# Expert token transposes in feed_forward moved from the tensor engine to DMA transposes of 16-bit halves, with the list selection and sync-queue order rearranged

A Trainium2 kernel in raw Bass, reviewed for correctness before it was run.

## The reference

~~~python
import numpy as np
import jax
import jax.numpy as jnp
def _softmax(x, axis=-1):
    return jax.nn.softmax(x, axis=axis)
def _gelu(x):
    return jax.nn.gelu(x, approximate=True)
def _silu(x):
    return jax.nn.silu(x)
def _sigmoid(x):
    return jax.nn.sigmoid(x)
def _layernorm(x, axis=-1, eps=1e-05):
    m = jnp.mean(x, axis=axis, keepdims=True)
    v = jnp.var(x, axis=axis, keepdims=True)
    return (x - m) / jnp.sqrt(v + eps)
def _scatter_add(tgt, idx, src, axis=0):
    return tgt.at[idx].add(src)
def _segment_sum(src, seg, n):
    return jax.ops.segment_sum(src, seg, n)
kernel_name = 'mk_seq_preln_d1_jaxref_r4_dba53b'
def setup_inputs(seed: int=0):
    np.random.seed(seed)
    _w = jnp.asarray
    def _L0_attn_setup():
        import jax, jax.numpy as jnp
        import numpy as np
        H = 256
        NH = 16
        HD = H // NH
        def rotate_half(x):
            x1, x2 = jnp.split(x, 2, axis=-1)
            return jnp.concatenate((-x2, x1), axis=-1)
        def apply_rope(q, k, cos, sin):
            q = q.astype(jnp.bfloat16)
            k = k.astype(jnp.bfloat16)
            cos = cos.astype(jnp.bfloat16)[None, None]
            sin = sin.astype(jnp.bfloat16)[None, None]
            n_prefix = q.shape[-2] - cos.shape[-2]
            q_pre, q_pat = jnp.split(q, [n_prefix], axis=-2)
            k_pre, k_pat = jnp.split(k, [n_prefix], axis=-2)
            q_pat = q_pat * cos + rotate_half(q_pat) * sin
            k_pat = k_pat * cos + rotate_half(k_pat) * sin
            q = jnp.concatenate([q_pre, q_pat], axis=-2).astype(jnp.float32)
            k = jnp.concatenate([k_pre, k_pat], axis=-2).astype(jnp.float32)
            return (q, k)
        key = jax.random.key(seed)
        ks = jax.random.split(key, 12)
        B, T, P = (16, 1029, 256)
        s = 1.0 / np.sqrt(H)
        return {'hidden_states': jax.random.normal(ks[0], (B, T, H), dtype=jnp.float32), 'cos': jax.random.uniform(ks[1], (P, HD), dtype=jnp.float32, minval=-1.0, maxval=1.0), 'sin': jax.random.uniform(ks[2], (P, HD), dtype=jnp.float32, minval=-1.0, maxval=1.0), 'wq': jax.random.normal(ks[3], (H, H), dtype=jnp.float32) * s, 'bq': jax.random.normal(ks[4], (H,), dtype=jnp.float32) * 0.01, 'wk': jax.random.normal(ks[5], (H, H), dtype=jnp.float32) * s, 'wv': jax.random.normal(ks[6], (H, H), dtype=jnp.float32) * s, 'bv': jax.random.normal(ks[7], (H,), dtype=jnp.float32) * 0.01, 'wo': jax.random.normal(ks[8], (H, H), dtype=jnp.float32) * s, 'bo': jax.random.normal(ks[9], (H,), dtype=jnp.float32) * 0.01}
    _L0_attn_in = _L0_attn_setup()
    def _L0_ffn_setup():
        import jax, jax.numpy as jnp
        import numpy as np
        B, S, D = (4, 1024, 256)
        E, F_EXP = (16, 512)
        F_C = 2.0
        F_SH = 512
        key = jax.random.key(seed)
        ks = jax.random.split(key, 8)
        s = 0.02
        return {'hidden_states': jax.random.normal(ks[0], (B, S, D), jnp.float32), 'gate_w': jax.random.normal(ks[1], (E, D), jnp.float32) * s, 'Wg': jax.random.normal(ks[2], (E, F_EXP, D), jnp.float32) * s, 'Wu': jax.random.normal(ks[3], (E, F_EXP, D), jnp.float32) * s, 'Wd': jax.random.normal(ks[4], (E, D, F_EXP), jnp.float32) * s, 'Ws_g': jax.random.normal(ks[5], (F_SH, D), jnp.float32) * s, 'Ws_u': jax.random.normal(ks[6], (F_SH, D), jnp.float32) * s, 'Ws_d': jax.random.normal(ks[7], (D, F_SH), jnp.float32) * s}
    _L0_ffn_in = _L0_ffn_setup()
    _d = {'L0_attn_hidden_states': _L0_attn_in['hidden_states'], 'L0_attn_cos': _L0_attn_in['cos'], 'L0_attn_sin': _L0_attn_in['sin'], 'L0_attn_wq': _L0_attn_in['wq'], 'L0_attn_bq': _L0_attn_in['bq'], 'L0_attn_wk': _L0_attn_in['wk'], 'L0_attn_wv': _L0_attn_in['wv'], 'L0_attn_bv': _L0_attn_in['bv'], 'L0_attn_wo': _L0_attn_in['wo'], 'L0_attn_bo': _L0_attn_in['bo'], 'L0_ffn_gate_w': _L0_ffn_in['gate_w'], 'L0_ffn_Wg': _L0_ffn_in['Wg'], 'L0_ffn_Wu': _L0_ffn_in['Wu'], 'L0_ffn_Wd': _L0_ffn_in['Wd'], 'L0_ffn_Ws_g': _L0_ffn_in['Ws_g'], 'L0_ffn_Ws_u': _L0_ffn_in['Ws_u'], 'L0_ffn_Ws_d': _L0_ffn_in['Ws_d']}
    _x0 = _d['L0_attn_hidden_states']
    _d['L0_attn_hidden_states'] = jax.random.normal(jax.random.fold_in(jax.random.key(seed), 1), (8, 1024, 256), dtype=_x0.dtype)
    del _x0
    return _d
def reference(L0_attn_hidden_states, L0_attn_cos, L0_attn_sin, L0_attn_wq, L0_attn_bq, L0_attn_wk, L0_attn_wv, L0_attn_bv, L0_attn_wo, L0_attn_bo, L0_ffn_gate_w, L0_ffn_Wg, L0_ffn_Wu, L0_ffn_Wd, L0_ffn_Ws_g, L0_ffn_Ws_u, L0_ffn_Ws_d):
    def _L0_attn_ref(hidden_states, cos, sin, wq, bq, wk, wv, bv, wo, bo):
        import jax, jax.numpy as jnp
        import numpy as np
        H = 256
        NH = 16
        HD = H // NH
        def rotate_half(x):
            x1, x2 = jnp.split(x, 2, axis=-1)
            return jnp.concatenate((-x2, x1), axis=-1)
        def apply_rope(q, k, cos, sin):
            q = q.astype(jnp.bfloat16)
            k = k.astype(jnp.bfloat16)
            cos = cos.astype(jnp.bfloat16)[None, None]
            sin = sin.astype(jnp.bfloat16)[None, None]
            n_prefix = q.shape[-2] - cos.shape[-2]
            q_pre, q_pat = jnp.split(q, [n_prefix], axis=-2)
            k_pre, k_pat = jnp.split(k, [n_prefix], axis=-2)
            q_pat = q_pat * cos + rotate_half(q_pat) * sin
            k_pat = k_pat * cos + rotate_half(k_pat) * sin
            q = jnp.concatenate([q_pre, q_pat], axis=-2).astype(jnp.float32)
            k = jnp.concatenate([k_pre, k_pat], axis=-2).astype(jnp.float32)
            return (q, k)
        B, T, _ = hidden_states.shape
        q = (hidden_states @ wq + bq).reshape(B, T, NH, HD).transpose(0, 2, 1, 3)
        k = (hidden_states @ wk).reshape(B, T, NH, HD).transpose(0, 2, 1, 3)
        v = (hidden_states @ wv + bv).reshape(B, T, NH, HD).transpose(0, 2, 1, 3)
        q, k = apply_rope(q, k, cos, sin)
        scale = 1.0 / jnp.sqrt(jnp.float32(HD))
        scores = jnp.einsum('bhqd,bhkd->bhqk', q, k) * scale
        attn = jax.nn.softmax(scores, axis=-1)
        out = jnp.einsum('bhqk,bhkd->bhqd', attn, v)
        out = out.transpose(0, 2, 1, 3).reshape(B, T, H)
        return out @ wo + bo
    def _L0_ffn_ref(hidden_states, gate_w, Wg, Wu, Wd, Ws_g, Ws_u, Ws_d):
        import jax, jax.numpy as jnp
        import numpy as np
        B, S, D = (4, 1024, 256)
        E, F_EXP = (16, 512)
        F_C = 2.0
        F_SH = 512
        b, s, d = hidden_states.shape
        e = gate_w.shape[0]
        cap = int(s * F_C / e)
        logits = jnp.einsum('bsd,ed->bse', hidden_states, gate_w)
        scores = jax.nn.softmax(logits, axis=-1).transpose(0, 2, 1)
        topk_w, topk_idx = jax.lax.top_k(scores, cap)
        x_tok = jnp.take_along_axis(hidden_states[:, None, :, :], topk_idx[..., None], axis=2)
        g = jnp.einsum('becd,efd->becf', x_tok, Wg)
        u = jnp.einsum('becd,efd->becf', x_tok, Wu)
        h = jax.nn.gelu(g, approximate=False) * u
        eo = jnp.einsum('becf,edf->becd', h, Wd) * topk_w[..., None]
        offs = (jnp.arange(b) * s)[:, None, None]
        flat_idx = (topk_idx + offs).reshape(-1)
        flat = jnp.zeros((b * s, d), hidden_states.dtype)
        flat = flat.at[flat_idx].add(eo.reshape(-1, d))
        out = flat.reshape(b, s, d)
        gs = jnp.einsum('bsd,fd->bsf', hidden_states, Ws_g)
        us = jnp.einsum('bsd,fd->bsf', hidden_states, Ws_u)
        shared = jnp.einsum('bsf,df->bsd', jax.nn.gelu(gs, approximate=False) * us, Ws_d)
        return out + shared
    x = L0_attn_hidden_states
    x = x + _L0_attn_ref(_layernorm(x, axis=-1), L0_attn_cos, L0_attn_sin, L0_attn_wq, L0_attn_bq, L0_attn_wk, L0_attn_wv, L0_attn_bv, L0_attn_wo, L0_attn_bo)
    x = x + _L0_ffn_ref(_layernorm(x, axis=-1), L0_ffn_gate_w, L0_ffn_Wg, L0_ffn_Wu, L0_ffn_Wd, L0_ffn_Ws_g, L0_ffn_Ws_u, L0_ffn_Ws_d)
    return x
_drawn_inputs = setup_inputs
def setup_inputs(seed=0):
    import zlib
    import numpy as np
    out = dict(_drawn_inputs(seed))
    spreads = {}
    factors = {'L0_attn_bq': 32.985,
     'L0_attn_bv': 5.825,
     'L0_attn_bo': 5.496,
     'L0_ffn_gate_w': 8.0,
     'L0_ffn_Wg': 8.0,
     'L0_ffn_Wu': 8.0,
     'L0_ffn_Wd': 8.0,
     'L0_ffn_Ws_g': 8.0,
     'L0_ffn_Ws_u': 8.0,
     'L0_ffn_Ws_d': 8.0}
    for name, (base, spread) in spreads.items():
        noise = np.random.default_rng([zlib.crc32(name.encode()), seed]).standard_normal(out[name].shape)
        drawn = base * np.exp(spread * noise) if base else spread * noise
        out[name] = jnp.asarray(drawn.astype(out[name].dtype))
    for name, factor in factors.items():
        out[name] = (out[name] * factor).astype(out[name].dtype)
    return out
~~~

## The kernel before

This version passed the check below.

Parts that the change does not touch are left out, as marked.

~~~python
import concourse.bass as bass
from concourse import mybir
from contextlib import ExitStack
F32 = mybir.dt.float32
BF16 = mybir.dt.bfloat16
FR = mybir.dt.float32r
I32 = mybir.dt.int32
U32 = mybir.dt.uint32
ALU = mybir.AluOpType
ACT = mybir.ActivationFunctionType
AX = mybir.AxisListType
P = 128
QUAD = 32
EPS = 1e-5
NEWTON_STEPS = 3
RSQRT_MAGIC = float(0x5F3759DF)
D, F, E = 256, 512, 16
class Tally:
    def __init__(self, sem, base=0):
        self.sem, self.base, self.n = sem, base, 0
    def inc(self, instruction):
        instruction.then_inc(self.sem, 1)
# ... lines 23 to 38 left out
RSQRT_STEPS = 3 + 3 * NEWTON_STEPS
# ... lines 40 to 45 left out
def attention(nc, d, ident, SC, B):
    H, NH, HD = 256, 16, 16
    T = 1024
    TT = T // P
    G = NH // 4
    KH = H // P
    STEPS = G * 2 * TT
    UNITS = 2 * G
    LEAD, LAG = 12, 2
    ROPE_TILES = 2
    ROT = 4
    RING = 3
    P_STEPS = 3
    LAST = B * STEPS
    CHECKS = 32 * UNITS * B
    TILES = (6, 7, 0, 1, 2, 3, 4, 5)
    BESIDE = {0: (-1, "aot", 0, 0), 1: (-1, "aot", 1, 0), 3: (0, "v", 7),
# ... lines 63 to 74 left out
    FIRST = {61: (1, "v", 0), 52: (1, "v", 1), 53: (1, "v", 2), 55: (1, "v", 3),
             58: (1, "v", 4), 59: (1, "v", 5), 60: (1, "v", 6), }
    EARLY = (0, 1, 2, 3, 6, 7, 8, 9)
    LATE = (51, 53, 54, 55, 57, 58, 59, 62)
# ... lines 79 to 90 left out
    HEAD = ([("xt", 0, h, half) for half in range(2) for h in range(KH)]
            + [(n, 0, i) for i in TILES for n in ("q", "k")]
            + [("bo",)])
    TAIL = ([("ot", B - 1, UNITS - 1)] + [("aot", B - 1, h, half) for half in range(2) for h in range(KH)]
            + [("proj", B - 1, i) for i in range(TT)] + [("x2t", B - 1, h, half) for half in range(2) for h in range(KH)]
            + [("lg", B - 1, n) for n in range(4)])
    ORDER = HEAD + [item for V in range(-LEAD, LAST)
                    for item in ([("ex", V, j) for j in range(4)] if V >= 0 else []) + beside(V)] + TAIL
    PLACE = {item: n for n, item in enumerate(ORDER)}
# ... lines 100 to 106 left out
    with ctx:
        def sb(name, shape, dt):
            return ctx.enter_context(nc.sbuf_tensor("sb_" + name, shape, dt))
        def sem(name):
            return ctx.enter_context(nc.semaphore(name))
        WH = sb("WH", [P, KH, 4 * H], FR)
        WL = sb("WL", [P, KH, 4 * H], FR)
# ... lines 114 to 118 left out
        QS = [sb(f"QS{n}", [P, H], F32) for n in range(2)]
        cosb = sb("cosb", [P, ROPE_TILES, HD], BF16)
        sinb = sb("sinb", [P, ROPE_TILES, HD], BF16)
        XA = sb("XA", [P, TT, H], F32)
        XR = sb("XR", [P, TT, H], F32)
        XN2 = sb("XN2", [P, TT, H], F32)
        XH = sb("XH", [P, KH, T], FR)
        XL = sb("XL", [P, KH, T], FR)
        XT = sb("XT", [P, KH, T], F32)
        AH = sb("AH", [P, KH, T], FR)
        AL = sb("AL", [P, KH, T], FR)
        QP = [sb(f"QP{n}", [P, G, TT, 4, QUAD], BF16) for n in range(2)]
        KP = sb("KP", [P, G, TT, 4, QUAD], BF16)
        QT = [sb(f"QT{g}", [P, T], BF16) for g in range(G)]
        KT = [sb(f"KT{g}", [P, T], BF16) for g in range(G)]
        VA = [sb(f"VA{n}", [P, TT, NH, QUAD], F32) for n in range(2)]
        PR = [sb(f"PR{n}", [P, 4, 512], F32) for n in range(P_STEPS)]
        OT = sb("OT", [P, 512], F32)
        AR = sb("AR", [P, 16, HD + 1], F32)
        AO = sb("AO", [P, TT, H], F32)
        W_raw = AO[:].rearrange("p a c -> p (a c)").rearrange("p (k n) -> p k n", k=KH)
        PJ = [sb(f"PJ{n}", [P, H], F32) for n in range(4)]
        LG = sb("LG", [P, TT, E], F32)
        MX = sb("MX", [P, 2, 2, 4, 4], F32)
        rest = sb("rest", [P, 4, 4], F32)
        RD = sb("RD", [P, 16], F32)
# ... lines 145 to 164 left out
        ring = [ctx.enter_context(nc.psum_tensor(f"ring{i}", [P, 512], F32)) for i in range(RING)]
        rot = [ctx.enter_context(nc.psum_tensor(f"rot{i}", [P, 512], F32)) for i in range(ROT)]
        pv_bank = ctx.enter_context(nc.psum_tensor("pv", [P, 512], F32))
# ... lines 168 to 211 left out
        N_CONST = 7
        block = ctx.enter_context(nc.Block())
        @block.sync
        def _(sp):
            def rows(name, b):
                return d[name][bass.ds(b * T, T), :].rearrange("(i p) h -> p i h", p=P)
            sp.dma_start(XA[:], rows("x", 0)).then_inc(xa_in, 16)
            sp.dma_start(ident[:], d["ident"]).then_inc(ident_in, 16)
            for n, name in enumerate(("wq", "wk", "wv", "wo")):
                sp.dma_start(W_raw[:, :, H * n:H * n + H], d[name].rearrange("(k p) n -> p k n", p=P)).then_inc(w_in, 16)
# ... lines 222 to 227 left out
            sp.dma_start(gw[:], d["gwT"].rearrange("(k p) e -> p k e", p=P)).then_inc(const_in, 16)
            def load_next(b):
                sp.wait_ge(rot_done, done(("xt", b - 1, 1, 1)))
                sp.dma_start(XA[:], rows("x", b)).then_inc(xa_in, 16)
# ... lines 232 to 238 left out
            def store_turned(b):
                sp.wait_ge(rot_done, done(("x2t", b, KH - 1, 1)))
                sp.dma_start(d["xn2T"][bass.ds(b * H, H), :].rearrange("(k p) t -> p k t", p=P), XT[:]).then_inc(xt2_out, 16)
            def turn_heads(b, g):
                sp.wait_ge(rope_done, ROPE_TILES * (2 * b + 1))
# ... lines 244 to 297 left out
        def _(pool):
# ... lines 299 to 341 left out
            def split(item, hi, lo, ready):
# ... lines 343 to 346 left out
                own.wait(pool)
                nc.gpsimd.tensor_tensor(lo[:, h, c], XT[:, h, c], hi[:, h, c].bitcast(F32), ALU.subtract).then_inc(ready, 1)
            def bias_q(b, i):
                pool.wait_ge(rot_done, done(("q", b, i)))
# ... lines 351 to 498 left out
        def _(dve):
# ... lines 500 to 521 left out
            def split(item, hi, lo, ready):
# ... lines 523 to 526 left out
                own.wait(dve)
                nc.vector.tensor_tensor(lo[:, h, c], XT[:, h, c], hi[:, h, c].bitcast(F32), ALU.subtract).then_inc(ready, 1)
            def maximum(m):
                unit, j, half, qt = check(m)
# ... lines 531 to 644 left out
        def _(act):
            act.wait_ge(w_in, 64)
            nc.scalar.copy(WH[:], W_raw[:]).then_inc(wh_ready, 1)
            def empty(item):
                n = PLACE[item]
                R = rot[n % ROT]
                kind = item[0]
                act.wait_ge(rot_full, n + 1)
                if kind == "ex":
                    _, V, j = item
                    if j == 0 and V >= P_STEPS:
                        act.wait_ge(pv_done, V - P_STEPS + 1)
                    out = nc.scalar.activation(PR[V % P_STEPS][:, j, :], R[:], ACT.Exp, scale=0.25)
                elif kind in ("xt", "aot", "x2t"):
                    _, b, h, half = item
                    if kind == "aot" and b and h == 0 and half == 0:
                        act.wait_ge(xt2_out, 16 * b)
                    if kind == "xt" and b >= 2:
                        act.wait_ge(as_ready, 4 * (b - 1))
                    if kind == "x2t" and b + 2 < B:
                        act.wait_ge(xs_ready, 4 * (b + 3))
                    elif kind == "x2t":
                        act.wait_ge(as_ready, 4 * (b + 1))
                    if kind == "xt" and b == 0:
                        nc.scalar.copy(XH[:, h, 512 * half:512 * half + 512], R[:]).then_inc(first_high, 1)
                    out = nc.scalar.copy(XT[:, h, 512 * half:512 * half + 512], R[:])
                elif kind == "q":
                    _, b, i = item
                    n = TT * b + TILES.index(i)
                    if n >= 2:
                        act.wait_ge(q_biased, n - 1)
                    out = nc.scalar.copy(QS[n % 2][:], R[:, 0:H])
                elif kind == "k":
                    _, b, i = item
                    if b and i == TILES[0]:
                        act.wait_ge(qk_turned[G - 1], 32 * b)
                    out = nc.scalar.copy(KP[:, :, i, :, 0:HD], R[:, 0:H].rearrange("p (g j c) -> p g j c", j=4, c=HD))
                elif kind == "v":
                    _, b, i = item
                    if i == 0:
                        act.wait_ge(fills, 2)
                    out = nc.scalar.copy(VA[b % 2][:, i, :, 0:HD], R[:, 0:H].rearrange("p (h c) -> p h c", c=HD))
                elif kind == "ot":
                    unit = UNITS * item[1] + item[2]
                    if unit:
                        act.wait_ge(ao_ready, unit)
                    out = nc.scalar.copy(AR[:], R[:].rearrange("p (a c) -> p a c", c=QUAD)[:, :, 0:HD + 1])
                elif kind == "bo":
                    out = nc.scalar.copy(PJ[0][:], R[:, 0:H])
                elif kind == "proj":
                    _, b, i = item
                    if TT * b + i >= 4:
                        act.wait_ge(x1_ready, TT * b + i - 3)
                    elif i == 0:
                        act.wait_ge(bo_ready, 1)
                    out = nc.scalar.copy(PJ[i % 4][:], R[:, 0:H])
                elif kind == "lg":
                    _, b, n = item
                    if b:
                        act.wait_ge(shifted_ready, b)
                    out = nc.scalar.copy(LG[:, 2 * n:2 * n + 2, :], R[:, 0:2 * E].rearrange("p (t e) -> p t e", e=E))
                out.then_inc(rot_done, 1)
            def evacuate(unit):
                act.wait_ge(pv_done, 8 * (unit + 1))
                nc.scalar.copy(OT[:], pv_bank[:]).then_inc(ot_ready, 1)
            def gate_powers(b):
                act.wait_ge(shifted_ready, b + 1)
                nc.scalar.activation(powers[:], shifted[:], ACT.Exp).then_inc(powers_ready, 1)
            act.wait_ge(ident_in, 16)
            nc.scalar.activation(act_scratch[:], ident[:, 0:1], ACT.Exp)
            for item in HEAD:
# ... lines 716 to 731 left out
        def _(pe):
            pe.wait_ge(ident_in, 16)
            def bank(item):
                n = PLACE[item]
                if n >= ROT:
                    pe.wait_ge(rot_done, n - ROT + 1)
                return rot[n % ROT]
            def turned(R, src, h, half):
                for m in range(4):
                    out = nc.tensor.transpose(R[:, P * m:P * m + P], src[:, 4 * half + m, P * h:P * h + P], ident[:])
                return out
            def fill(item):
                R = bank(item)
                kind = item[0]
                if kind == "xt":
                    _, b, h, half = item
                    pe.wait_ge(xn_ready[half], 2 * (b + 1))
                    out = turned(R, XA, h, half)
                elif kind == "aot":
                    _, b, h, half = item
                    pe.wait_ge(ao_ready, UNITS * b + UNITS - 1 + half)
                    out = turned(R, AO, h, half)
                elif kind == "x2t":
                    _, b, h, half = item
                    pe.wait_ge(xn2_ready[half], 2 * (b + 1))
                    out = turned(R, XN2, h, half)
                elif kind in ("q", "k", "v"):
                    _, b, i = item
                    n = ("q", "k", "v").index(kind)
                    if b == 0:
                        pe.wait_ge(wl_ready, 1)
                    pe.wait_ge(xs_ready, 4 * b + (4 if i >= 4 else 2))
                    for h in range(KH):
                        out = three(nc, R[:, 0:H], (XH, WH), (XL, WL), (slice(None), h, slice(P * i, P * i + P)),
# ... lines 766 to 770 left out
                elif kind == "ot":
                    pe.wait_ge(ot_ready, UNITS * item[1] + item[2] + 1)
                    for m in range(4):
                        out = nc.tensor.transpose(R[:, P * m:P * m + P], OT[:, P * m:P * m + P], ident[:])
                elif kind == "proj":
                    _, b, i = item
                    pe.wait_ge(as_ready, 4 * b + (4 if i >= 4 else 2))
                    for h in range(KH):
                        out = three(nc, R[:, 0:H], (AH, WH), (AL, WL), (slice(None), h, slice(P * i, P * i + P)),
                                    (slice(None), h, slice(3 * H, 4 * H)), h == 0, h == KH - 1)
                elif kind == "lg":
                    _, b, n = item
                    pe.wait_ge(rot_done, done(("x2t", b, 1, n // 2)))
                    for m in range(2):
                        i = 2 * n + m
# ... lines 786 to 791 left out
            def score_rows(m):
                unit, j, half, qt = check(m)
                b, g = unit // UNITS, unit % UNITS // 2
                if m % 64 == 0:
                    pe.wait_ge(qk_turned[g], 32 * (b + 1))
                if m >= RING:
                    pe.wait_ge(ring_done, m - RING + 1)
                r = head(j)
                nc.tensor.matmul(ring[m % RING][:], QT[g][r, P * qt:P * qt + P], KT[g][r, 512 * half:512 * half + 512],
                                 start=True, stop=True, tile_position=(r.start, 0)).then_inc(ring_full, 1)
            def score_turned(V, j):
                unit = V // 8
                b, g, qh, kt = unit // UNITS, unit % UNITS // 2, unit % 2, V % 8
                if kt == 0 and j == 0:
                    pe.wait_ge(q2_turned[unit % 2], 16 * (unit // 2 + 1))
                R = bank(("ex", V, j))
                r = head(j)
                nc.tensor.matmul(R[:], KT[g][r, P * kt:P * kt + P], QT[g][r, 512 * qh:512 * qh + 512], start=True, stop=True,
                                 tile_position=(r.start, 0)).then_inc(rot_full, 1)
            def weigh_values(V):
                unit, kt = V // 8, V % 8
                b, g = unit // UNITS, unit % UNITS // 2
                if kt == 0 and unit:
                    pe.wait_ge(ot_ready, unit)
                pe.wait_ge(rot_done, done(("ex", V, 3)))
                for j in range(4):
                    out = nc.tensor.matmul(pv_bank[head(j), :], VA[b % 2][:, kt, 4 * g + j, :], PR[V % P_STEPS][:, j, :],
# ... lines 819 to 844 left out
KD, KF = D // P, F // P
CAP = 128
def feed_forward(nc, d, ident, SC, B):
    T = 1024
    TT = T // P
    BE = B * E
    CT = 4
    N = CT * P
    RS, RE = B, E // 2
    KS, KE = 2, 4
    SHARED = RS * KS
    ROUNDS = CAP // 8
    THREES, TWOS = 4, 2
    STORED = 16 * RS
    ROWS = 16 * CT
    ctx = ExitStack()
    with ctx:
        def sb(name, shape, dt):
            return ctx.enter_context(nc.sbuf_tensor("ff_" + name, shape, dt))
        def sem(name):
            return ctx.enter_context(nc.semaphore("ff_" + name))
        shapes = [[P, KD, F], [P, KD, F], [P, KF, D]]
        W = [sb(f"W{i}", shape, F32) for i, shape in enumerate(shapes)]
        WH, WL = [[[sb(f"W{part}{q}{i}", shape, FR) for i, shape in enumerate(shapes)] for q in range(2)] for part in "HL"]
        XG = [sb(f"XG{c}", [P, CT, D], F32) for c in range(2)]
        XT = [x[:].rearrange("p t d -> p (t d)").rearrange("p (k n) -> p k n", k=KD) for x in XG]
        XH = [sb(f"XH{c}", [P, KD, N], FR) for c in range(2)]
        XL = [sb(f"XL{c}", [P, KD, N], FR) for c in range(2)]
        GL = [sb(f"GL{c}", [P, N], F32) for c in range(2)]
        HF = [sb(f"HF{c}", [P, N], F32) for c in range(2)]
        HH = [sb(f"HH{c}", [P, KF, N], FR) for c in range(2)]
        HL = [sb(f"HL{c}", [P, KF, N], FR) for c in range(2)]
        YS = [sb(f"YS{c}", [P, CT, D], F32) for c in range(2)]
        X1 = [sb(f"X1{c}", [P, CT, D], F32) for c in range(2)]
        sct = sb("sct", [BE, T], F32)
        vals = sb("vals", [BE, CAP], F32)
        inds = sb("inds", [BE, CAP], U32)
        indf = sb("indf", [BE, CAP], F32)
        row0 = sb("row0", [BE, 1], F32)
        v8 = sb("v8", [BE, 8], F32)
        i8 = sb("i8", [BE, 8], U32)
        dve_scratch = sb("dve_scratch", [P, 1], F32)
        taken_scores = sb("taken_scores", [P, B, E], F32)
        taken_rows = sb("taken_rows", [P, B, E], U32)
        rows_in = sb("rows_in", [P, B], U32)
        rows_out = sb("rows_out", [P, B], U32)
        WC = [sb(f"WC{q}", [P, B], F32) for q in range(2)]
        pool_scratch = sb("pool_scratch", [P, 1], F32)
        gu = [ctx.enter_context(nc.psum_tensor(f"ff_gu{i}", [P, 2, 512], F32)) for i in range(2)]
        turned = ctx.enter_context(nc.psum_tensor("ff_turned", [P, KD, 512], F32))
        y = ctx.enter_context(nc.psum_tensor("ff_y", [P, 2, 512], F32))
        row0_in = sem("row0_in")
        w_in = [sem(f"w_in{i}") for i in range(3)]
        wh_ready = sem("wh_ready")
        wl_ready = sem("wl_ready")
        shared_in = [sem(f"shared_in{c}") for c in range(2)]
        gathered = [sem(f"gathered{c}") for c in range(2)]
        x1_in = [sem(f"x1_in{c}") for c in range(2)]
        turned_full = sem("turned_full")
        xh_ready = sem("xh_ready")
        xl_ready = sem("xl_ready")
        gu_full = sem("gu_full")
        gelu_ready = sem("gelu_ready")
        hf_ready = sem("hf_ready")
        hh_ready = sem("hh_ready")
        hl_ready = sem("hl_ready")
        y_full = sem("y_full")
        ys_ready = sem("ys_ready")
# ... lines 913 to 924 left out
        block = ctx.enter_context(nc.Block())
        def groups(engine, body, R, upto=None, since=0):
            upto = R if upto is None else upto
            if since == 0:
# ... lines 929 to 933 left out
            if upto == R:
                body(R - 1, False, True)
        def known(n, least):
            return isinstance(n, int) and n < least
        class Chunk:
            def __init__(self, shared, r, k):
                self.shared, self.r, self.k, self.c = shared, r, k, k % 2
                self.n = KS * r + k if shared else SHARED + KE * r + k
# ... lines 942 to 947 left out
                self.ys_before = self.n if shared else SHARED + CT * (self.n - SHARED)
        def following(ch, last):
            if ch.shared:
                if ch.k < KS - 1:
                    return Chunk(True, ch.r, ch.k + 1)
                return Chunk(False, 0, 0) if last else Chunk(True, ch.r + 1, 0)
            if ch.k < KE - 1:
                return Chunk(False, ch.r, ch.k + 1)
            return None if last else Chunk(False, ch.r + 1, 0)
        def before(ch, first):
            if ch.shared:
                if ch.k:
                    return Chunk(True, ch.r, ch.k - 1)
                return None if first else Chunk(True, ch.r - 1, KS - 1)
            if ch.k:
                return Chunk(False, ch.r, ch.k - 1)
            return Chunk(True, RS - 1, KS - 1) if first else Chunk(False, ch.r - 1, KE - 1)
        def coming_expert(ch, last):
            if ch.shared:
                return (0, 0) if last else None
            if last and ch.k >= 2:
                return None
            return ch.expert + 1, 1 - ch.q
        def turn_of(e):
            return 0 if e is None else e + 1
        @block.sync
        def _(sp):
# ... lines 975 to 983 left out
            def load(r, k):
                n = r * KS + k
                if not known(n, 2):
                    sp.wait_ge(xl_ready, n - 1)
                sp.dma_start(XT[k % 2], d["xn2T"][bass.ds(r * D, D), N * k:N * k + N].rearrange("(k p) t -> p k t", p=P)
                             ).then_inc(shared_in[k % 2], 16)
            def load_x1(r, k):
# ... lines 991 to 993 left out
                sp.dma_start(X1[k % 2][:], rows("out", n)).then_inc(x1_in[k % 2], 16)
            def store(r, k):
                n = r * KS + k
                sp.wait_ge(ys_ready, n + 1)
                sp.dma_start(rows("out", n), YS[k % 2][:]).then_inc(shared_out[k % 2], 16)
            load(0, 0)
            load_weights(None)
            sp.dma_start(row0[:], d["row0"][0:BE, :]).then_inc(row0_in, 16)
            load(0, 1)
            load_x1(0, 0)
            sp.wait_ge(wl_ready, 3)
            load_weights(0)
            def shared_group(r, first, last):
                for k in range(KS):
                    if not last:
                        load(r + 1, k)
                    if not (first and k == 0):
                        store(r if k else r - 1, (k - 1) % KS)
                    if not (last and k == KS - 1):
                        load_x1(r if k < KS - 1 else r + 1, (k + 1) % KS)
            groups(sp, shared_group, RS)
            store(RS - 1, KS - 1)
            def load_next(e):
                sp.wait_ge(wl_ready, 3 * (turn_of(e) + 1))
                load_weights(e + 1)
            for c in range(2):
                sp.wait_ge(gathered[c], ROWS)
            load_next(0)
            with sp.Fori(1, E - 1) as e:
                load_next(e)
        @block.gpsimd
        def _(pool):
            def settle(own):
                if not isinstance(own.base, int) or own.base + own.n > 0:
                    own.wait(pool)
                own.inc(nc.gpsimd.tensor_tensor(pool_scratch[:], ident[:, 0:1], ident[:, 0:1], ALU.mult))
            def take_rows(to, e, own, taken):
                settle(own)
                nc.gpsimd.tensor_copy(to[:], taken_rows[:, :, bass.ds(e, 1)].rearrange("p b a -> p (b a)")
                                      ).then_inc(taken, 1)
                pool.wait_ge(taken, e + 1)
            def gather(ch, own):
                if ch.k % 2 == 0:
                    if not known(ch.expert, 1):
                        for c in range(2):
                            pool.wait_ge(gathered[c], ROWS * ch.expert)
                    take_rows(rows_in, ch.expert, own, ic_ready)
                if known(ch.n, SHARED + 2):
                    pool.wait_ge(xl_ready, ch.n - 1)
                else:
                    pool.wait_ge(turned_full, ch.n - SHARED - 1)
                settle(own)
                for t in range(CT):
                    b = CT * (ch.k % 2) + t
                    nc.gpsimd.indirect_dma_start(
                        out=XG[ch.c][:, t, :], out_offset=None, in_=d["xn2"],
                        in_offset=bass.IndirectOffsetOnAxis(ap=rows_in[:, b:b + 1], axis=0)).then_inc(gathered[ch.c], 16)
            def scatter(ch, own):
                if ch.k % 2 == 0:
                    for c in range(2):
                        if known(ch.expert, 1):
                            pool.wait_ge(shared_out[c], STORED)
                        else:
                            pool.wait_ge(scattered[c], ROWS * ch.expert)
                    take_rows(rows_out, ch.expert, own, oc_ready)
                pool.wait_ge(ys_ready, ch.ys_before + CT)
                settle(own)
                for t in range(CT):
                    b = CT * (ch.k % 2) + t
                    nc.gpsimd.indirect_dma_start(
                        out=d["out"], out_offset=bass.IndirectOffsetOnAxis(ap=rows_out[:, b:b + 1], axis=0),
                        in_=YS[ch.c][:, t, :], in_offset=None, compute_op=ALU.add).then_inc(scattered[ch.c], 16)
            pool.wait_ge(lists_ready, 1)
            own = Tally(settled)
            gather(Chunk(False, 0, 0), own)
            gather(Chunk(False, 0, 1), own)
            HEAD = own.n
            PER = 2 * KE + 2 * (KE // 2)
# ... lines 1072 to 1081 left out
            for c in range(2):
                pool.wait_ge(scattered[c], ROWS * E)
        @block.scalar
        def _(act):
            def split_weights(e, q, i):
                act.wait_ge(w_in[i], 16 * (turn_of(e) + 1))
                nc.scalar.copy(WH[q][i][:], W[i][:]).then_inc(wh_ready, 1)
            def split_tokens(ch):
                if ch.shared:
                    act.wait_ge(ch.x_in, ch.x_count)
                    if not known(ch.n, 2):
                        act.wait_ge(gu_full, KF * (ch.n - 1))
                    nc.scalar.copy(XH[ch.c][:], XT[ch.c]).then_inc(xh_ready, 1)
                else:
                    act.wait_ge(turned_full, ch.n - SHARED + 1)
                    nc.scalar.copy(XH[ch.c][:], turned[:, :, 0:N]).then_inc(xh_ready, 1)
            def gelu(ch, f):
                act.wait_ge(gu_full, KF * ch.n + f + 1)
                nc.scalar.activation(GL[f % 2][:], gu[f % 2][:, 0, 0:N], ACT.Gelu).then_inc(gelu_ready, 1)
            def high(ch, f):
                act.wait_ge(hf_ready, KF * ch.n + f + 1)
                nc.scalar.copy(HH[ch.c][:, f, :], HF[f % 2][:]).then_inc(hh_ready, 1)
            def chunk(ch, last):
                after = following(ch, last)
                coming = coming_expert(ch, last)
                gelu(ch, 0)
                gelu(ch, 1)
                high(ch, 0)
                if after:
                    split_tokens(after)
                gelu(ch, 2)
                high(ch, 1)
                gelu(ch, 3)
                high(ch, 2)
                if coming and ch.k % 2 == 0:
                    if not known(ch.n, 1):
                        act.wait_ge(y_full, ch.n)
                    split_weights(*coming, 0)
                elif coming:
                    split_weights(*coming, 2)
# ... lines 1122 to 1131 left out
        def _(dve):
            def split_weights(e, q, i):
                dve.wait_ge(wh_ready, 3 * turn_of(e) + i + 1)
                nc.vector.tensor_tensor(WL[q][i][:], W[i][:], WH[q][i][:].bitcast(F32),
                                        ALU.subtract).then_inc(wl_ready, 1)
            def take_scores(e, q):
                if not known(e, 2):
                    dve.wait_ge(ys_ready, SHARED + CT * 2 * (e - 1))
                nc.vector.tensor_copy(WC[q][:], taken_scores[:, :, bass.ds(e, 1)].rearrange("p b a -> p (b a)")
                                      ).then_inc(wc_ready, 1)
            def split_tokens(ch):
                dve.wait_ge(xh_ready, ch.n + 1)
                nc.vector.tensor_tensor(XL[ch.c][:], XT[ch.c] if ch.shared else turned[:, :, 0:N],
                                        XH[ch.c][:].bitcast(F32), ALU.subtract).then_inc(xl_ready, 1)
            def product(ch, f):
                i = KF * ch.n + f
                if not known(i, 2):
                    dve.wait_ge(hl_ready, i - 1)
                dve.wait_ge(gelu_ready, i + 1)
                nc.vector.tensor_tensor(HF[f % 2][:], GL[f % 2][:], gu[f % 2][:, 1, 0:N], ALU.mult).then_inc(hf_ready, 1)
            def low(ch, f):
                dve.wait_ge(hh_ready, KF * ch.n + f + 1)
                nc.vector.tensor_tensor(HL[ch.c][:, f, :], HF[f % 2][:], HH[ch.c][:, f, :].bitcast(F32),
                                        ALU.subtract).then_inc(hl_ready, 1)
            def result(ch):
                dve.wait_ge(y_full, ch.n + 1)
                if ch.shared and not known(ch.n, 2):
                    dve.wait_ge(shared_out[ch.c], 16 * ch.nth)
                elif not ch.shared and known(ch.n, SHARED + 2):
                    dve.wait_ge(shared_out[ch.c], STORED)
                elif not ch.shared:
                    dve.wait_ge(scattered[ch.c], ROWS * ch.nth)
                yv = y[:].rearrange("p a (c n) -> p (a c) n", n=D)
                if ch.shared:
                    dve.wait_ge(x1_in[ch.c], 16 * (ch.nth + 1))
                    nc.vector.tensor_tensor(YS[ch.c][:], yv, X1[ch.c][:], ALU.add).then_inc(ys_ready, 1)
                else:
# ... lines 1169 to 1184 left out
            def chunk(ch, first, last, own=None, s=0, parts=range(0)):
                def choose(n, more=False):
                    for p in parts[n:] if more else parts[n:n + 1]:
                        select(s + p // 3, p % 3, own)
                after = following(ch, last)
                past = before(ch, first)
                coming = coming_expert(ch, last)
                product(ch, 0)
                product(ch, 1)
                low(ch, 0)
                choose(0)
                choose(1)
                if after:
                    split_tokens(after)
                if past:
                    result(past)
                product(ch, 2)
                low(ch, 1)
                product(ch, 3)
                low(ch, 2)
                if coming:
                    split_weights(*coming, 0 if ch.k % 2 == 0 else 2)
# ... lines 1207 to 1223 left out
            def two_rounds(r, first, last):
# ... lines 1225 to 1227 left out
                chunk(Chunk(True, r, 1), False, last, own, s, range(3, 6))
            def shared_group(r, first, last):
                for k in range(KS):
                    chunk(Chunk(True, r, k), first and k == 0, last)
# ... lines 1232 to 1234 left out
            assert 3 * THREES + 2 * TWOS == ROUNDS
            groups(dve, three_rounds, RS, THREES)
            groups(dve, two_rounds, RS, THREES + TWOS, THREES)
            own = Tally(own_sem, 3 * ROUNDS)
            own.wait(dve)
            own.inc(nc.vector.tensor_copy(indf[:], inds[:]))
            own.wait(dve)
            dve.wait_ge(row0_in, 16)
            nc.vector.tensor_scalar(indf[:], indf[:], row0[:], None, ALU.add).then_inc(sel_ready, 1)
            groups(dve, shared_group, RS, RS - 1, THREES + TWOS)
            dve.wait_ge(sel_full, 1)
            own.inc(nc.vector.tensor_copy(taken_scores[:].rearrange("p b e -> p (b e)"), turned[:, 0, 0:BE]))
            nc.vector.tensor_copy(taken_rows[:].rearrange("p b e -> p (b e)"), turned[:, 1, 0:BE]).then_inc(lists_ready, 1)
            own.wait(dve)
            shared_group(RS - 1, False, True)
            groups(dve, group, RE)
            result(Chunk(False, RE - 1, KE - 1))
        @block.tensor
        def _(pe):
            def turn_tokens(ch):
                pe.wait_ge(ch.x_in, ch.x_count)
                if known(ch.n, SHARED + 1):
                    pe.wait_ge(lists_ready, 1)
                else:
                    pe.wait_ge(xl_ready, ch.n)
                for c in range(KD):
                    for t in range(CT):
                        out = nc.tensor.transpose(turned[:, c, P * t:P * t + P], XG[ch.c][:, t, P * c:P * c + P], ident[:])
                out.then_inc(turned_full, 1)
            def up(ch, f):
                i = KF * ch.n + f
                if not known(i, 2):
                    pe.wait_ge(hf_ready, i - 1)
                for m in range(2):
                    for c in range(KD):
                        out = three(nc, gu[f % 2][:, m, 0:N], (WH[ch.q][m], XH[ch.c]), (WL[ch.q][m], XL[ch.c]),
                                    (slice(None), c, slice(P * f, P * f + P)), (slice(None), c, slice(None)),
                                    c == 0, c == KD - 1)
                out.then_inc(gu_full, 1)
            def need_weights(ch, i):
                if not ch.shared or known(ch.n, 1):
                    pe.wait_ge(wl_ready, 3 * ch.turn + i)
            def down(ch):
                pe.wait_ge(hl_ready, KF * (ch.n + 1))
                need_weights(ch, 3)
                if known(ch.n, 1):
                    pe.wait_ge(sct_ready, 1)
                else:
                    pe.wait_ge(ys_ready, ch.ys_before)
                for t in range(CT):
                    for f in range(KF):
                        out = three(nc, y[:, t // 2, D * (t % 2):D * (t % 2) + D], (HH[ch.c], WH[ch.q][2]), (HL[ch.c], WL[ch.q][2]),
                                    (slice(None), f, slice(P * t, P * t + P)), (slice(None), f, slice(None)),
                                    f == 0, f == KF - 1)
                out.then_inc(y_full, 1)
            def chunk(ch, first, last):
                after = following(ch, last)
                past = before(ch, first)
                if ch.k % 2 == 0:
                    need_weights(ch, 2)
                pe.wait_ge(xl_ready, ch.n + 1)
                up(ch, 0)
                up(ch, 1)
                if after and not after.shared:
                    turn_tokens(after)
                if past:
                    down(past)
                up(ch, 2)
                up(ch, 3)
            for t in range(TT):
                out = nc.tensor.transpose(y[0:BE, t // 4, P * (t % 4):P * (t % 4) + P], SC[:, t, :], ident[:])
            out.then_inc(sct_full, 1)
            def shared_group(r, first, last):
                for k in range(KS):
                    chunk(Chunk(True, r, k), first and k == 0, last)
            def group(r, first, last):
                for k in range(KE):
                    chunk(Chunk(False, r, k), first and k == 0, last)
            groups(pe, shared_group, RS, RS - 1)
            pe.wait_ge(sel_ready, 1)
            nc.tensor.transpose(turned[:, 0, 0:BE], vals[:], ident[0:BE, 0:BE])
            nc.tensor.transpose(turned[:, 1, 0:BE], indf[:], ident[0:BE, 0:BE]).then_inc(sel_full, 1)
            shared_group(RS - 1, False, True)
            groups(pe, group, RE)
            down(Chunk(False, RE - 1, KE - 1))
def program(nc, d, B):
    d["xn2T"] = nc.dram_tensor("xn2T", (B * D, 1024), F32, kind="Internal").ap()
    with ExitStack() as ctx:
        SC = ctx.enter_context(nc.sbuf_tensor("gate_scores", [P, 1024 // P, B * E], F32))
        ident = ctx.enter_context(nc.sbuf_tensor("identity", [P, P], F32))
        attention(nc, d, ident, SC, B)
        feed_forward(nc, d, ident, SC, B)
def kernel(**inputs):
# ... lines 1328 to 1331 left out
    B, T, H = a["hidden_states"].shape
# ... lines 1333 to 1344 left out
    d = {n: nc.dram_tensor(n, v.shape, mybir.dt.from_np(v.dtype), kind="ExternalInput").ap() for n, v in arrays.items()}
    d["xn2"] = nc.dram_tensor("xn2", (B * T, H), F32, kind="Internal").ap()
    d["out"] = nc.dram_tensor("out", (B * T, H), F32, kind="ExternalOutput").ap()
# ... lines 1348 to 1351 left out
~~~

## The change

The gathered expert tokens no longer go through fp32 identity transposes into PSUM. ScalarE splits each fp32 word into two uint16 halves, the sync queue transposes each half with the 2-byte crossbar transpose, and VectorE interleaves the halves back into `XT`, bit for bit. This takes work off TensorE and lets expert tokens use the same SBUF split as shared tokens. The list selection moves one shared chunk earlier and take-apart runs two chunks ahead, so the longer path can hide behind compute.

~~~diff
--- before.py
+++ after.py
@@ -5,8 +5,9 @@
 BF16 = mybir.dt.bfloat16
 FR = mybir.dt.float32r
 I32 = mybir.dt.int32
 U32 = mybir.dt.uint32
+U16 = mybir.dt.uint16
 ALU = mybir.AluOpType
 ACT = mybir.ActivationFunctionType
 AX = mybir.AxisListType
 P = 128
@@ -875,8 +876,10 @@
         HH = [sb(f"HH{c}", [P, KF, N], FR) for c in range(2)]
         HL = [sb(f"HL{c}", [P, KF, N], FR) for c in range(2)]
         YS = [sb(f"YS{c}", [P, CT, D], F32) for c in range(2)]
         X1 = [sb(f"X1{c}", [P, CT, D], F32) for c in range(2)]
+        halves = [sb(f"halves{c}", [P, 2, CT * D], U16) for c in range(2)]
+        turned_halves = [sb(f"turned_halves{c}", [P, 2, CT * KD, P], U16) for c in range(2)]
         sct = sb("sct", [BE, T], F32)
         vals = sb("vals", [BE, CAP], F32)
         inds = sb("inds", [BE, CAP], U32)
         indf = sb("indf", [BE, CAP], F32)
@@ -899,9 +902,11 @@
         wl_ready = sem("wl_ready")
         shared_in = [sem(f"shared_in{c}") for c in range(2)]
         gathered = [sem(f"gathered{c}") for c in range(2)]
         x1_in = [sem(f"x1_in{c}") for c in range(2)]
-        turned_full = sem("turned_full")
+        halves_ready = sem("halves_ready")
+        halves_turned = [sem(f"halves_turned{c}") for c in range(2)]
+        joined = sem("joined")
         xh_ready = sem("xh_ready")
         xl_ready = sem("xl_ready")
         gu_full = sem("gu_full")
         gelu_ready = sem("gelu_ready")
@@ -961,8 +966,15 @@
                 return None if first else Chunk(True, ch.r - 1, KS - 1)
             if ch.k:
                 return Chunk(False, ch.r, ch.k - 1)
             return Chunk(True, RS - 1, KS - 1) if first else Chunk(False, ch.r - 1, KE - 1)
+        def second(ch, last):
+            n = ch.k + 2
+            if ch.shared:
+                return Chunk(False, 0, ch.k) if last else None
+            if n < KE:
+                return Chunk(False, ch.r, n)
+            return None if last else Chunk(False, ch.r + 1, n - KE)
         def coming_expert(ch, last):
             if ch.shared:
                 return (0, 0) if last else None
             if last and ch.k >= 2:
@@ -1002,26 +1014,37 @@
             load(0, 1)
             load_x1(0, 0)
             sp.wait_ge(wl_ready, 3)
             load_weights(0)
+            def turn_halves(nth, c):
+                sp.wait_ge(halves_ready, 2 * nth + c + 1)
+                if not known(nth, 1):
+                    sp.wait_ge(joined, 2 * (nth - 1) + c + 1)
+                for h in range(2):
+                    sp.dma_start_transpose(turned_halves[c][:, h].bitcast(BF16), halves[c][:, h].bitcast(BF16)
+                                           ).then_inc(halves_turned[c], 16)
             def shared_group(r, first, last):
                 for k in range(KS):
                     if not last:
                         load(r + 1, k)
                     if not (first and k == 0):
                         store(r if k else r - 1, (k - 1) % KS)
                     if not (last and k == KS - 1):
                         load_x1(r if k < KS - 1 else r + 1, (k + 1) % KS)
+                    if last:
+                        turn_halves(0, k)
             groups(sp, shared_group, RS)
-            store(RS - 1, KS - 1)
             def load_next(e):
                 sp.wait_ge(wl_ready, 3 * (turn_of(e) + 1))
                 load_weights(e + 1)
+            load_next(0)
+            store(RS - 1, KS - 1)
             for c in range(2):
-                sp.wait_ge(gathered[c], ROWS)
-            load_next(0)
+                turn_halves(1, c)
             with sp.Fori(1, E - 1) as e:
                 load_next(e)
+                for c in range(2):
+                    turn_halves(e + 1, c)
         @block.gpsimd
         def _(pool):
             def settle(own):
                 if not isinstance(own.base, int) or own.base + own.n > 0:
@@ -1037,12 +1060,9 @@
                     if not known(ch.expert, 1):
                         for c in range(2):
                             pool.wait_ge(gathered[c], ROWS * ch.expert)
                     take_rows(rows_in, ch.expert, own, ic_ready)
-                if known(ch.n, SHARED + 2):
-                    pool.wait_ge(xl_ready, ch.n - 1)
-                else:
-                    pool.wait_ge(turned_full, ch.n - SHARED - 1)
+                pool.wait_ge(xl_ready, ch.n - 1)
                 settle(own)
                 for t in range(CT):
                     b = CT * (ch.k % 2) + t
                     nc.gpsimd.indirect_dma_start(
@@ -1088,14 +1108,19 @@
                 nc.scalar.copy(WH[q][i][:], W[i][:]).then_inc(wh_ready, 1)
             def split_tokens(ch):
                 if ch.shared:
                     act.wait_ge(ch.x_in, ch.x_count)
-                    if not known(ch.n, 2):
-                        act.wait_ge(gu_full, KF * (ch.n - 1))
-                    nc.scalar.copy(XH[ch.c][:], XT[ch.c]).then_inc(xh_ready, 1)
                 else:
-                    act.wait_ge(turned_full, ch.n - SHARED + 1)
-                    nc.scalar.copy(XH[ch.c][:], turned[:, :, 0:N]).then_inc(xh_ready, 1)
+                    act.wait_ge(joined, ch.n - SHARED + 1)
+                if not known(ch.n, 2):
+                    act.wait_ge(gu_full, KF * (ch.n - 1))
+                nc.scalar.copy(XH[ch.c][:], XT[ch.c]).then_inc(xh_ready, 1)
+            def take_apart(ch):
+                act.wait_ge(ch.x_in, ch.x_count)
+                if not known(ch.nth, 1):
+                    act.wait_ge(halves_turned[ch.c], 32 * ch.nth)
+                words = XG[ch.c][:].rearrange("p t d -> p (t d)").bitcast(U16).rearrange("p (d h) -> p h d", h=2)
+                nc.scalar.copy(halves[ch.c][:], words).then_inc(halves_ready, 1)
             def gelu(ch, f):
                 act.wait_ge(gu_full, KF * ch.n + f + 1)
                 nc.scalar.activation(GL[f % 2][:], gu[f % 2][:, 0, 0:N], ACT.Gelu).then_inc(gelu_ready, 1)
             def high(ch, f):
@@ -1108,8 +1133,10 @@
                 gelu(ch, 1)
                 high(ch, 0)
                 if after:
                     split_tokens(after)
+                if second(ch, last):
+                    take_apart(second(ch, last))
                 gelu(ch, 2)
                 high(ch, 1)
                 gelu(ch, 3)
                 high(ch, 2)
@@ -1140,10 +1167,16 @@
                 nc.vector.tensor_copy(WC[q][:], taken_scores[:, :, bass.ds(e, 1)].rearrange("p b a -> p (b a)")
                                       ).then_inc(wc_ready, 1)
             def split_tokens(ch):
                 dve.wait_ge(xh_ready, ch.n + 1)
-                nc.vector.tensor_tensor(XL[ch.c][:], XT[ch.c] if ch.shared else turned[:, :, 0:N],
+                nc.vector.tensor_tensor(XL[ch.c][:], XT[ch.c],
                                         XH[ch.c][:].bitcast(F32), ALU.subtract).then_inc(xl_ready, 1)
+            def put_together(ch):
+                dve.wait_ge(halves_turned[ch.c], 32 * (ch.nth + 1))
+                words = XT[ch.c].rearrange("p k n -> p (k n)").bitcast(U16).rearrange("p (k t n h) -> p h k t n", k=KD, t=CT, h=2)
+                for h in range(2):
+                    out = nc.vector.tensor_copy(words[:, h], turned_halves[ch.c][:, h].rearrange("p (t k) n -> p k t n", k=KD))
+                out.then_inc(joined, 1)
             def product(ch, f):
                 i = KF * ch.n + f
                 if not known(i, 2):
                     dve.wait_ge(hl_ready, i - 1)
@@ -1193,8 +1226,10 @@
                 product(ch, 1)
                 low(ch, 0)
                 choose(0)
                 choose(1)
+                if after and not after.shared:
+                    put_together(after)
                 if after:
                     split_tokens(after)
                 if past:
                     result(past)
@@ -1240,28 +1275,20 @@
             own.inc(nc.vector.tensor_copy(indf[:], inds[:]))
             own.wait(dve)
             dve.wait_ge(row0_in, 16)
             nc.vector.tensor_scalar(indf[:], indf[:], row0[:], None, ALU.add).then_inc(sel_ready, 1)
-            groups(dve, shared_group, RS, RS - 1, THREES + TWOS)
+            assert THREES + TWOS == RS - 2
+            chunk(Chunk(True, RS - 2, 0), False, False)
             dve.wait_ge(sel_full, 1)
             own.inc(nc.vector.tensor_copy(taken_scores[:].rearrange("p b e -> p (b e)"), turned[:, 0, 0:BE]))
             nc.vector.tensor_copy(taken_rows[:].rearrange("p b e -> p (b e)"), turned[:, 1, 0:BE]).then_inc(lists_ready, 1)
             own.wait(dve)
+            chunk(Chunk(True, RS - 2, 1), False, False)
             shared_group(RS - 1, False, True)
             groups(dve, group, RE)
             result(Chunk(False, RE - 1, KE - 1))
         @block.tensor
         def _(pe):
-            def turn_tokens(ch):
-                pe.wait_ge(ch.x_in, ch.x_count)
-                if known(ch.n, SHARED + 1):
-                    pe.wait_ge(lists_ready, 1)
-                else:
-                    pe.wait_ge(xl_ready, ch.n)
-                for c in range(KD):
-                    for t in range(CT):
-                        out = nc.tensor.transpose(turned[:, c, P * t:P * t + P], XG[ch.c][:, t, P * c:P * c + P], ident[:])
-                out.then_inc(turned_full, 1)
             def up(ch, f):
                 i = KF * ch.n + f
                 if not known(i, 2):
                     pe.wait_ge(hf_ready, i - 1)
@@ -1287,17 +1314,14 @@
                                     (slice(None), f, slice(P * t, P * t + P)), (slice(None), f, slice(None)),
                                     f == 0, f == KF - 1)
                 out.then_inc(y_full, 1)
             def chunk(ch, first, last):
-                after = following(ch, last)
                 past = before(ch, first)
                 if ch.k % 2 == 0:
                     need_weights(ch, 2)
                 pe.wait_ge(xl_ready, ch.n + 1)
                 up(ch, 0)
                 up(ch, 1)
-                if after and not after.shared:
-                    turn_tokens(after)
                 if past:
                     down(past)
                 up(ch, 2)
                 up(ch, 3)
@@ -1309,12 +1333,14 @@
                     chunk(Chunk(True, r, k), first and k == 0, last)
             def group(r, first, last):
                 for k in range(KE):
                     chunk(Chunk(False, r, k), first and k == 0, last)
-            groups(pe, shared_group, RS, RS - 1)
+            groups(pe, shared_group, RS, RS - 2)
+            chunk(Chunk(True, RS - 2, 0), False, False)
             pe.wait_ge(sel_ready, 1)
             nc.tensor.transpose(turned[:, 0, 0:BE], vals[:], ident[0:BE, 0:BE])
             nc.tensor.transpose(turned[:, 1, 0:BE], indf[:], ident[0:BE, 0:BE]).then_inc(sel_full, 1)
+            chunk(Chunk(True, RS - 2, 1), False, False)
             shared_group(RS - 1, False, True)
             groups(pe, group, RE)
             down(Chunk(False, RE - 1, KE - 1))
 def program(nc, d, B):
~~~

## The check

The check is the build for the chip, then a run in the instruction-level simulator with its race detector on. The run must end, and the outputs must be finite and agree with the reference within bounds. The ways it can end:

A. it passes
B. a data race: two accesses to the same memory (SBUF, PSUM or DRAM) that nothing orders, a PSUM bank conflict among them
C. a semaphore race: a wait that different increments can meet, or an increment or clear that is not ordered with a wait and can change what the wait sees
D. deadlock or hang: instructions wait on each other for ever, whether the build finds the cycle, the simulator stops, or the run times out
E. NaN or inf turns up in an output or on the way
F. wrong values: finite, but they differ from the reference by more than the check allows
G. a read of memory that was never written or still holds another tile's data, or an access out of bounds
H. the build refuses the kernel: no space, an operand or instruction that the hardware rules do not allow, or a check of the builder such as low-precision accumulation
I. the chip stops the program with an error

## The review, before the run

Constants: B=8, RS=8, SHARED=16, KE=4. Expert chunks are n=16..47, and ROWS=64.

**Layout.** `halves[p,h,x]` has x = 256t+128k+q, so block x//128 is 2t+k. The transpose gives `turned_halves[q,h,2t+k,p]`. The view `"p (t k) n -> p k t n"` then writes word k·512+t·128+p, which is `XT[q,k,128t+p]`. Take-apart and join use the same h order. uint16 values are exact through fp32, so a correct run keeps every bit.

**`XG`/`XT` (one memory).**
- The gather of n waits `pool.wait_ge(xl_ready, ch.n - 1)`, which is chunk n-2's last read of that buffer.
- ACT reads it after `ch.x_in`.
- DVE overwrites it after `halves_turned`, which follows `halves_ready` and so the ACT read.
- DVE's own later read follows `xh_ready`, which ACT raises after `joined`. The same-engine read-after-write is therefore closed.

**`halves`.** ACT rewrites only after `halves_turned[c] >= 32*nth`, when both transposes of the previous use are complete. 

**`turned_halves`.** SP waits `joined >= 2*(nth-1)+c+1`, so the earlier DVE copies are done. `joined` rides only on the second copy. The base kernel already frees a `rot` bank from the second of two ACT copies, so in-order completion is accepted there.

**`XH`/`XL`.** The added expert wait `gu_full >= KF*(n-1)` covers PE's reads of chunk n-2. `XL` inherits it through `xh_ready`.

**Counts.** `turn_halves` runs for nth 0 (last shared group), 1, and e+1=2..15. That is 16 uses per buffer, matching 32 take-aparts and 32 joins. No increment of the next use can satisfy a `halves_turned` wait early, because the next transpose needs `joined`.

**Deadlock.**
- ACT now needs gather(n+2) inside chunk n. The pool loop is not shown. The old PE order (turn n+2 before down n) would have hung had scatter(n) preceded gather(n+2), so at most scatter(n-1) precedes it.
- scatter(n-1) needs `result(n-1)` in DVE chunk n. That depends on ACT's first gelus, `high(ch, 0)` and `split_tokens(after)`, all issued before `take_apart`. It also needs down(n-1), whose inputs come from chunk n-1.
- On SP, `load_next(0)` waits wl_ready 6, reached in DVE chunk 15. `put_together(16)`, earlier in that chunk, needs only `turn_halves(0,0)`, already issued.
- `store(7,1)` waits for DVE chunk 16, which needs `turn_halves(0,1)`, also already issued.
- In the loop, `load_next(e)` is reached at DVE chunk 15+2e. The transpose behind it is needed at chunk 17+2e.

**Selection.** The DVE split is 0..11, 12, lists, 13, 14–15, and PE matches it. `assert THREES + TWOS == RS - 2` gives 6 == 6. `turned` now has one writer and one reader, ordered by `sel_full`.

**Space.** The new tensors add 16 KiB per partition to roughly 152 KiB, under the usable ~208 KiB. PSUM is unchanged. Transposes stay on one queue, so the crossbar rule in the Trainium skill (DMA: Bandwidth & Descriptors) about two transposing streams is respected. The half offsets of 2048 bytes keep the required 32-byte alignment.

**Least trusted place.** `halves[c][:, h].bitcast(BF16)` feeds the transpose. Low halves are arbitrary bits, and about 1 in 256 has an all-ones bf16 exponent, hence an Inf or NaN pattern. A raw move is harmless. A finiteness check on DMA data would stop the run. Even quieted NaNs would move only low mantissa bits, well below any plausible bound. ACT and DVE see the halves as integers, so they are immune.

The second doubt is the builder: a size-changing `.bitcast(U16)` and a uint16 ScalarE copy. Neither appears in the shown part of the old kernel. The operands fit the pattern dimensions.

A 0.63, B 0.04, C 0.02, D 0.06, E 0.12, F 0.04, G 0.01, H 0.07, I 0.01

Forecast: A

## The result

The version produced NaN or inf.

~~~text
NonfiniteError: ff_halves0 has 534 nan elements, 0.40740966796875%
~~~

## The repair

A later version passed the same check. Against the failing version:

~~~diff
--- before.py
+++ after.py
@@ -1014,19 +1014,19 @@
             load(0, 1)
             load_x1(0, 0)
             sp.wait_ge(wl_ready, 3)
             load_weights(0)
             def turn_halves(nth, c):
                 sp.wait_ge(halves_ready, 2 * nth + c + 1)
                 if not known(nth, 1):
                     sp.wait_ge(joined, 2 * (nth - 1) + c + 1)
                 for h in range(2):
-                    sp.dma_start_transpose(turned_halves[c][:, h].bitcast(BF16), halves[c][:, h].bitcast(BF16)
+                    sp.dma_start_transpose(turned_halves[c][:, h], halves[c][:, h]
                                            ).then_inc(halves_turned[c], 16)
             def shared_group(r, first, last):
                 for k in range(KS):
                     if not last:
                         load(r + 1, k)
                     if not (first and k == 0):
                         store(r if k else r - 1, (k - 1) % KS)
                     if not (last and k == KS - 1):
                         load_x1(r if k < KS - 1 else r + 1, (k + 1) % KS)
@@ -1034,19 +1034,19 @@
                         turn_halves(0, k)
             groups(sp, shared_group, RS)
             def load_next(e):
                 sp.wait_ge(wl_ready, 3 * (turn_of(e) + 1))
                 load_weights(e + 1)
             load_next(0)
             store(RS - 1, KS - 1)
             for c in range(2):
                 turn_halves(1, c)
-            with sp.Fori(1, E - 1) as e:
+            for e in range(1, E - 1):
                 load_next(e)
                 for c in range(2):
                     turn_halves(e + 1, c)
         @block.gpsimd
         def _(pool):
             def settle(own):
                 if not isinstance(own.base, int) or own.base + own.n > 0:
                     own.wait(pool)
                 own.inc(nc.gpsimd.tensor_tensor(pool_scratch[:], ident[:, 0:1], ident[:, 0:1], ALU.mult))
~~~

## Which parts matter

Each of these was run through the same check:

- only the part of the repair at lines 1023 to 1023 (from `sp.dma_start_transpose(turned_halves[c][:, h].bitcast(BF16), halves[c]`) of the failing version: passed the check
- only the part of the repair at lines 1043 to 1043 (from `with sp.Fori(1, E - 1) as e:`) of the failing version: produced NaN or inf, as before

## Why

The fault is the dtype under which the transposes read their source. `halves` is allocated as `U16`, and ScalarE fills it with the two 16-bit halves of each fp32 word of `XG`. `turn_halves` then hands each half to the crossbar as a float: `sp.dma_start_transpose(turned_halves[c][:, h].bitcast(BF16), halves[c][:, h].bitcast(BF16)`.

The two halves behave differently under that view.
- The high half of a finite fp32 word carries the word's sign and exponent, so read as bf16 it is finite.
- The low half is the bottom 16 bits of the mantissa, which are effectively random. Its bits 14 to 7 become a bf16 exponent. That field is all ones in about 1 of 256 words, and the word is then NaN, or Inf when the remaining seven bits are zero.

The message fits this in three ways.
- **Which access.** 534 elements at 0.40740966796875% make a total of 131072. That is 128 × 1024, one half of one buffer, the shape of `halves[c][:, h]`. ScalarE's write covers both halves, 262144 elements, and is typed `U16`. So the read by a transpose was refused, not the write that filled the buffer. The name is also that of the source, `ff_halves0`, not `ff_turned_halves0`.
- **How many.** 131072 / 256 = 512 words are expected to have an all-ones exponent. About 4 of them would be Inf, which leaves about 508 NaN. The spread is about 23, so 534 is an ordinary draw.
- **Which half.** Only the low half can give such a count. In `"p (d h) -> p h d"` that is h=0 if the lower address holds the low bits; the count does not by itself say which h it was.

The message gives no trip. The first transpose of `halves` on the sync queue is h=0 of `turn_halves(0, 0)`, in the last shared group. With that byte order about 508 NaN patterns are expected there, so it is very probably the one that stopped. No misordering or uninitialised read is needed: the data were right and the label was wrong.

The repair that matters is the line at 1023, which drops both bitcasts and transposes `halves[c][:, h]` into `turned_halves[c][:, h]` as uint16. Run alone, it passed. An integer view has no NaN, the same bytes move, and VectorE interleaves them as integers as before. This states the true type of the data, and the finiteness check stays in force for real floats elsewhere.

The other part, `with sp.Fori(1, E - 1) as e:` turned into a Python loop, has nothing to do with the fault. Run alone it still produced NaN or inf, and line 1023 passes without it.

The evidence does not settle whether the failing version would have given correct outputs had the check let it go on. That is not run. If the move keeps bits, its outputs equal the repaired version's.

## On a chip

Probably only the checker objects: source and destination have the same 2-byte dtype, so by the code the transpose is a move without a cast. No page or run shows how the crossbar treats bf16 NaN patterns; if it quieted them, one low mantissa bit of about one fp32 word in 500 would change. The Trainium skill (DMA: Bandwidth & Descriptors) lists bf16 and fp16 for the ucode transpose path, so what a chip does with the repaired uint16 form also rests on nothing shown beyond the build and the simulator accepting it.

## The review in hindsight

The review found the cause and chose the wrong letter. It named `halves[c][:, h].bitcast(BF16)` as the least trusted place, gave the 1-in-256 rate, and wrote that "A finiteness check on DMA data would stop the run." It then put E at 0.12 and forecast A.

What went wrong is the weight given to that sentence. "A raw move is harmless." holds for the bits, but it does not answer whether the simulator examines the operands of a DMA that are typed as floats. The list of endings counts NaN or inf "on the way", which pointed towards such a check, and the forecast still gave E only 0.12.

Carrying the review's own rate through would have sharpened it: 131072 words per half times 1/256 is about 512 non-finite patterns in the very first low-half transpose. Given such a check, failure was all but certain, so E from this cause hung on one unknown about the tool. The code also showed that the float view served no arithmetic: the buffers were `U16` on both sides, and only the transposes saw bf16.

The statement that ScalarE and VectorE see integers was right and agrees with the repair. The ordering, count and space arguments also agree with the run of line 1023 alone, which passed.

## What to carry to other kernels

When raw bits travel through a buffer, look at the dtype of every access to it, data moves included: the simulator here refused a transpose whose source, viewed as bf16, held NaN patterns. Work out how many such patterns the data must contain; the low 16 bits of fp32 data viewed as bf16 give about one non-finite word in 256. Prefer an integer dtype for bit fragments where the instruction accepts it, and check that each engine on the way carries the integers exactly: VectorE's fp32 arithmetic is exact only below 2^24, which 16-bit fragments satisfy and 32-bit words need not. The element total implied by a tool's count and percentage can identify which access tripped it.
